# A change to a kernel

A Trainium2 kernel in raw Bass. Each change is traced through the code before it is run; then its result is given, and at the end why.

## The inputs

From the reference program:

~~~python
kernel_name = 'mk_seq_postln_d1_jaxref_r4_c9e7ab'
_drawn_inputs = setup_inputs
def setup_inputs(seed: int=0):
    np.random.seed(seed)
    _w = jnp.asarray
    def _L0_attn_setup():
        import jax, jax.numpy as jnp
        import numpy as np
        B, T, D_MODEL, D_STATE = (8, 512, 256, 64)
        key = jax.random.key(seed)
        ks = jax.random.split(key, 11)
        def lecun(k, shape):
            fan_in = shape[0]
            return jax.random.normal(k, shape, jnp.float32) / jnp.sqrt(jnp.float32(fan_in))
        return {'x': jax.random.normal(ks[0], (B, T, D_MODEL), jnp.float32), 'W_in': lecun(ks[1], (D_MODEL, D_STATE)), 'b_in': jnp.zeros((D_STATE,), jnp.float32), 'W_gate': lecun(ks[2], (D_MODEL, D_MODEL)), 'b_gate': jnp.zeros((D_MODEL,), jnp.float32), 'A': lecun(ks[3], (D_STATE, D_STATE)), 'Bm': lecun(ks[4], (D_STATE, D_STATE)), 'C': lecun(ks[5], (D_MODEL, D_STATE)), 'D': lecun(ks[6], (D_MODEL, D_STATE)), 'W_out': lecun(ks[7], (D_MODEL, D_MODEL)), 'b_out': jnp.zeros((D_MODEL,), jnp.float32)}
    _L0_attn_in = _L0_attn_setup()
    def _L0_ffn_setup():
        import jax, jax.numpy as jnp
        import numpy as np
        def _binarize(w):
            alpha = jax.lax.stop_gradient(jnp.mean(jnp.abs(w), axis=1, keepdims=True))
            bw = alpha * jnp.sign(w)
            return w + jax.lax.stop_gradient(bw - w)
        key = jax.random.key(seed)
        k1, k2, k3, k4, k5 = jax.random.split(key, 5)
        D, H = (256, 1024)
        x = jax.random.normal(k1, (64, 196, D), dtype=jnp.float32)
        w1 = jax.random.normal(k2, (H, D), dtype=jnp.float32) * 0.02
        b1 = jax.random.normal(k3, (H,), dtype=jnp.float32) * 0.02
        w2 = jax.random.normal(k4, (D, H), dtype=jnp.float32) * 0.02
        b2 = jax.random.normal(k5, (D,), dtype=jnp.float32) * 0.02
        return {'x': x, 'w1': w1, 'b1': b1, 'w2': w2, 'b2': b2}
    _L0_ffn_in = _L0_ffn_setup()
    _d = {'L0_attn_x': _L0_attn_in['x'], 'L0_attn_W_in': _L0_attn_in['W_in'], 'L0_attn_b_in': _L0_attn_in['b_in'], 'L0_attn_W_gate': _L0_attn_in['W_gate'], 'L0_attn_b_gate': _L0_attn_in['b_gate'], 'L0_attn_A': _L0_attn_in['A'], 'L0_attn_Bm': _L0_attn_in['Bm'], 'L0_attn_C': _L0_attn_in['C'], 'L0_attn_D': _L0_attn_in['D'], 'L0_attn_W_out': _L0_attn_in['W_out'], 'L0_attn_b_out': _L0_attn_in['b_out'], 'L0_ffn_w1': _L0_ffn_in['w1'], 'L0_ffn_b1': _L0_ffn_in['b1'], 'L0_ffn_w2': _L0_ffn_in['w2'], 'L0_ffn_b2': _L0_ffn_in['b2']}
    _x0 = _d['L0_attn_x']
    _d['L0_attn_x'] = jax.random.normal(jax.random.fold_in(jax.random.key(seed), 1), (2, 4096, 256), dtype=_x0.dtype)
    del _x0
    return _d
def setup_inputs(seed=0):
    import zlib
    import numpy as np
    out = dict(_drawn_inputs(seed))
    spreads = {'L0_attn_b_in': (0.0, 0.52), 'L0_attn_b_gate': (0.0, 0.727), 'L0_attn_b_out': (0.0, 0.1)}
    factors = {'L0_ffn_b1': 8.0, 'L0_ffn_b2': 2.923}
    for name, (base, spread) in spreads.items():
        noise = np.random.default_rng([zlib.crc32(name.encode()), seed]).standard_normal(out[name].shape)
        drawn = base * np.exp(spread * noise) if base else spread * noise
        out[name] = jnp.asarray(drawn.astype(out[name].dtype))
    for name, factor in factors.items():
        out[name] = (out[name] * factor).astype(out[name].dtype)
    return out
~~~

## The kernel

This version passes the check below. Parts that the changes do not touch are left out, as marked.

~~~python
from contextlib import ExitStack
import concourse.bass as bass
from concourse import mybir
F32 = mybir.dt.float32
F16 = mybir.dt.float16
F32R = mybir.dt.float32r
I32 = mybir.dt.int32
ALU = mybir.AluOpType
ACT = mybir.ActivationFunctionType
AX = mybir.AxisListType
P = 128
STEPS = 4
RING = 3
WARM = 40
LN_EPS = 1e-5
# ... lines 16 to 19 left out
def gated_rnn_ffn(nc, x, W_in, b_in, W_gate, b_gate, A, Bm, C, D, W_out, b_out, w1, b1, w2, b2, out):
    BATCH, T, DM = x.shape
    NS = A.shape[0]
    H = w1.shape[0]
    KD = DM // P
    HC = H // P
    CHUNKS = P // BATCH
    L = T // CHUNKS
    NB = L // STEPS
    N = STEPS * P
    T0 = L - WARM
    B0 = T0 // STEPS
    LATE = 5
    GATED = NB - LATE
# ... lines 34 to 38 left out
    out_rows = out.rearrange("b (c s) d -> (b c) s d", s=L)
    with ExitStack() as ctx:
        def sb(name, shape, dt=F32):
            return ctx.enter_context(nc.sbuf_tensor(name, shape, dt))
        def sem(name):
            return ctx.enter_context(nc.semaphore(name))
        xT = sb("xT", [P, NB, KD, N])
        gT = sb("gT", [P, NB, KD, N])
        hu = sb("hu", [P, L + 1, P])
        with nc.sbuf_tensor("w_in", [P, KD, P], F32) as w_in:
            pass
        cd_lo = sb("cd_lo", [P, DM], F32R)
# ... lines 51 to 54 left out
        cd_hi = sb("cd_hi", [P, DM], F32R)
        w1s = sb("w1s", [P, KD, H], F16)
# ... lines 57 to 59 left out
        b1_col = sb("b1_col", [P, HC])
        alpha1 = sb("alpha1", [P, HC])
        alpha2 = sb("alpha2", [P, KD])
        alpha2_row = sb("alpha2_row", [P, DM])
        half_b_out = sb("half_b_out", [P, DM])
        b2_row = sb("b2_row", [P, DM])
        ident = sb("ident", [P, P])
# ... lines 67 to 83 stand in the diff
                nc.sbuf_tensor("w_gate_lo", [P, KD, DM], F32R) as w_gate_lo:
            pass
# ... lines 86 to 92 stand in the diff
        s_wrec = sem("recurrence_weights_in")
# ... lines 94 to 134 left out
        s_hulo = sem("hu_lo_ready")
        s_ymm = sem("y_product")
        s_t = sem("gated_y_ready")
        s_ys = sem("ys_ready")
        s_yhi = sem("ys_hi_ready")
        s_ylo = sem("ys_lo_ready")
        s_wsplit = sem("w_out_parts_ready")
# ... lines 142 to 152 stand in the diff
        s_xlo = sem("x1_lo_ready")
        s_x1b = sem("residual_ready")
        s_f1 = sem("hidden_product")
        s_gelu = sem("gelu_ready")
# ... lines 157 to 169 stand in the diff
            "p b (h s k r) -> p b h s k r", h=2, s=STEPS, k=KD)
        STAGED = 4
        w1_stage = gT[:, NB - 2:NB].rearrange("p b k n -> p (b k n)").rearrange("p (j d) -> p j d", d=DM)
        w2_stage = gT[:, NB - STAGED:NB - 2].rearrange("p b k n -> p (b k n)").rearrange("p (k h) -> p k h", k=KD)
# ... lines 174 to 190 left out
        hid_scale = small[:, 13:14]
# ... lines 192 to 198 stand in the diff
            eng.wait_ge(s_const, 3)
        block = ctx.enter_context(nc.Block())
        @block.sync
        def _(sp):
            for s in range(STEPS):
                sp.dma_start(xrow_buf(0)[:, s, :], x_rows[:, T0 + s, :]).then_inc(s_x0[s], 16)
            for o in range(1, RING):
                sp.dma_start(xrow_buf(o), x_rows[:, T0 + o * STEPS:T0 + (o + 1) * STEPS, :]).then_inc(s_xin[o], 16)
# ... lines 207 to 211 left out
            for o in range(NB - B0 - 1, NB):
                block_o = (B0 + o) % NB
                sp.wait_ge(s_xt, (o - RING + 1) * STEPS)
                sp.dma_start(xrow_buf(o % RING), x_rows[:, block_o * STEPS:(block_o + 1) * STEPS, :]
                             ).then_inc(s_xin[o % RING], 16)
            sp.dma_start(w1_stage, w1.rearrange("(p j) d -> p j d", j=HC)).then_inc(s_w12, 16)
            sp.dma_start(w2_stage, w2.rearrange("(k p) h -> p k h", p=P)).then_inc(s_w12, 16)
# ... lines 219 to 238 stand in the diff
            pool.memset(ident[:, :], 0.0).then_inc(s_ident, 1)
# ... lines 240 to 245 stand in the diff
                               pattern=[[-1, P]], channel_multiplier=1).then_inc(s_const, 1)
# ... lines 247 to 251 left out
            pool.dma_start(b1_col[:, :], b1.rearrange("(p j) -> p j", j=HC)).then_inc(s_wc, 16)
# ... lines 253 to 264 left out
            def hu_low(n, half):
                apart(pool)
                pool.wait_ge(s_huhi, n * 2 + (half + 1 - 2 * WHOLE_Y))
                pool.tensor_tensor(hu_lo[HALVES[half], :, :], beside(n, half), hu_hi[HALVES[half], :, :].bitcast(F32),
                                   ALU.subtract).then_inc(s_hulo, 1)
            def mix(n):
                for m in range(KD):
# ... lines 272 to 351 stand in the diff
            act.dma_start(b_in_col[NS:P, :], b_in.rearrange("(s a) -> s a", a=1)).then_inc(s_bin, 16)
# ... lines 353 to 364 left out
            def gate(j, m):
                act.wait_ge(s_gmm, j * KD + m + 1)
                nc.scalar.activation(gT[:, j, m, :], bank[m][:, :], ACT.Sigmoid,
                                     bias=b_gate_col[:, m:m + 1]).then_inc(s_g, 1)
# ... lines 369 to 397 left out
            def ys_high(n, m, first=False):
                act.wait_ge(s_ys, n * KD + m + 1)
                if m == 0 and not first:
                    act.wait_ge(s_omm, n * 2)
                nc.scalar.activation(ys_hi[:, m, :], gT[:, n, m, :], ACT.Copy).then_inc(s_yhi, 1)
            def x1_hi(n, pair):
                act.wait_ge(s_x1t, n * 2 + pair + 1)
# ... lines 405 to 435 stand in the diff
                if n == GATED + 2:
                    for m in range(KD):
                        ys_high(0, m, first=True)
            for pair in range(2):
                x1_hi(0, pair)
            nc.scalar.activation(small[0:1, 29:30], ident[0:1, 0:1], ACT.Gelu)
# ... lines 442 to 453 stand in the diff
                for k in range(KD):
                    done = nc.tensor.transpose(bank[s][:, k * P:(k + 1) * P],
                                               xrow_buf(slot)[:, s, k * P:(k + 1) * P], ident[:, :])
                done.then_inc(s_xt, 1)
            def u_part(o, j, half, k):
                if k == 0:
                    pe.wait_ge(s_xtr, o * STEPS + 2 * half + 2)
                done = nc.tensor.matmul(bank[4 + half][:, 0:N // 2], w_in[:, k, :],
# ... lines 462 to 621 left out
            with pe.If(differ):
                with pe.Fori(0, CHUNKS) as r:
                    with pe.Fori(0, L // 2) as j:
                        for s in range(2):
                            pe.wait_ge(s_rh, r * (L + 1) + j * 2 + s + 1)
                            scan_step(j * 2 + s, s, s_rscan)
            def whole_y_products(n):
                pe.wait_ge(s_shift, n * STEPS + STEPS)
                for m in range(KD):
                    if n > 0:
                        pe.wait_ge(s_t, n * KD - KD + m + 1)
# ... lines 633 to 648 stand in the diff
                    pe.wait_ge(s_xlo, n * 2 - 1 + pair)
                for e in range(2):
                    tile = 2 * pair + e
                    rows = slice(tile * P, (tile + 1) * P)
                    parts = [(ys, w, k) for k in range(KD)
                             for ys, w in ((ys_hi[:, k, rows], w_out_hi), (ys_hi[:, k, rows], w_out_lo),
                                           (ys_lo[:, k, rows], w_out_hi))]
                    for i, (ys, w, k) in enumerate(parts):
                        done = nc.tensor.matmul(bank[6 + pair][:, e * DM:(e + 1) * DM], ys, w[:, k, :],
                                                start=(i == 0), stop=(i == len(parts) - 1))
                done.then_inc(s_omm, 1)
            def x1_transposes(n, pair):
                pe.wait_ge(s_x1, n * 2 + pair + 1)
                for e in range(2):
                    for k in range(KD):
                        at = (e * KD + k) * P
                        done = nc.tensor.transpose(bank[6 + pair][:, at:at + P],
# ... lines 666 to 678 stand in the diff
            def ffn_out(n, c, first=False):
# ... lines 680 to 686 stand in the diff
                                                w2s[:, c, :], start=(c == 0 and part == 0 and tile % 2 == 0),
                                                stop=(c == HC - 1 and part == 1 and tile % 2 == 1))
                done.then_inc(s_f2, 1)
# ... lines 690 to 707 stand in the diff
            gate_block(GATED + 2, gate_product)
            gate_block(GATED + 3, gate_product)
            for pair in range(2):
                out_products(0, pair, first=True)
            whole_y_products(1)
# ... lines 713 to 719 stand in the diff
            with pe.Fori(1, NB - 2) as i:
                iteration(i, True, True)
            iteration(NB - 2, False, True)
# ... lines 723 to 725 left out
        def _(dve):
# ... lines 727 to 810 left out
            def keep_x(j):
                dve.wait_ge(s_g, j * KD + KD)
                nc.vector.scalar_tensor_tensor(
                    out=xT[:, j].rearrange("p k n -> p (k n)"), in0=gT[:, j].rearrange("p k n -> p (k n)"),
                    scalar=-1.0, in1=xT[:, j].rearrange("p k n -> p (k n)"), op0=ALU.add,
                    op1=ALU.mult)
# ... lines 817 to 868 left out
            with dve.If(differ):
                nc.vector.tensor_copy(guess, end_state).then_inc(s_rh, 1)
                with dve.Fori(1, CHUNKS) as r:
                    dve.wait_ge(s_rh, r * (L + 1))
                    nc.vector.tensor_copy(guess, end_state).then_inc(s_rh, 1)
                dve.wait_ge(s_rh, CHUNKS * (L + 1))
            nc.vector.tensor_copy(small[:, 31:32], inv_scale).then_inc(s_done, 1)
# ... lines 876 to 922 stand in the diff
                    out=x1T[:, n, 1, 2 * pair:2 * pair + 2].rearrange("p s k r -> p (s k r)"),
                    in0=bank[6 + pair][:, :], scalar=X_SCALE,
                    in1=x1T[:, n, 0, 2 * pair:2 * pair + 2].rearrange("p s k r -> p (s k r)"),
# ... lines 926 to 1021 stand in the diff
                        dve.wait_ge(s_shift, step)
                    nc.vector.tensor_copy(hu[0:NS, step, :], hu[0:NS, step + 1, :]).then_inc(s_shift, 1)
# ... lines 1024 to 1086 stand in the diff
    import numpy as _np
# ... lines 1088 to 1097 left out
    args.append(nc.dram_tensor("out_rows", shape, _mybir.dt.float32, kind="ExternalOutput").ap())
# ... lines 1099 to 1101 left out
~~~

## The check

Each version is built for the chip and then run in the instruction-level simulator with its race detector on. The run must end, and the outputs must be finite and agree with the reference within bounds. A version can fail by a data race, a semaphore race, a deadlock, NaN or inf, wrong values, a read of memory that it has not written, or a refusal by the build. The simulator fills memory that was never written with NaN and refuses most reads of bytes that still belong to an earlier tile. The race detector takes semaphore waits and drains, with what follows from them, as order. Queue order serves between TensorE's matmuls and transposes, except in the row-tile case below; on another engine it does not order a compute instruction's write after an earlier compute instruction's read, whatever the distance. It also counts as data races, when nothing orders them, two engines on one PSUM bank and 32-partition quadrant, reads included; two matmuls from different row tiles of one tiling mode into one bank and quadrant; and two Pool instructions in which different Q7 cores both read or both write the same 16 partitions, the cores being counted from each operand's start partition. A wait on an engine's compute instruction covers its earlier compute instructions. Most reads of SBUF or PSUM bytes last written under another tensor's name are refused, padding included.

## Change 1, to the kernel above

~~~diff
--- before.py
+++ after.py
@@ -67,17 +67,15 @@
         ident16 = sb("ident16", [P, P], F16)
         small = sb("small", [P, 32])
         neg_half = sb("neg_half", [P, STEPS])
+        neg_one = sb("neg_one", [P, STEPS])
+        eps = sb("eps", [P, STEPS])
         flag_i = sb("flag_i", [1, 1], I32)
         with nc.sbuf_tensor("xg_hi", [P, 2, KD, N], F32R) as xg_hi, nc.sbuf_tensor("xg_lo", [P, 2, KD, N], F32R) as xg_lo:
             pass
-        g32 = sb("g32", [P, 2, N])
-        with nc.sbuf_tensor("fin", [P, STEPS, DM], F32) as fin:
-            pass
+        x_load = sb("x_load", [P, STEPS, DM])
         hu_hi = sb("hu_hi", [P, STEPS, P], F32R)
         hu_lo = sb("hu_lo", [P, STEPS, P], F32R)
         ys_hi = sb("ys_hi", [P, KD, N], F32R)
-        with nc.sbuf_tensor("x_load", [P, STEPS, DM], F32) as x_load:
-            pass
         ys_lo = sb("ys_lo", [P, KD, N], F32R)
         x1_rows = sb("x1_rows", [P, STEPS, DM])
         with nc.sbuf_tensor("w_gate_hi", [P, KD, DM], F32R) as w_gate_hi, \
@@ -86,7 +84,9 @@
         hid = sb("hid", [P, 3, 2, N], F16)
         stats = sb("stats", [P, 2, STEPS, 6])
         moments = sb("moments", [P, 2, STEPS, 2])
-        rstd = sb("rstd", [P, 2, STEPS])
+        rstd1 = sb("rstd1", [P, STEPS])
+        rstd2 = sb("rstd2", [P, NB, STEPS])
+        shift2 = sb("shift2", [P, NB, STEPS])
         bank = [ctx.enter_context(nc.psum_tensor(f"bank{i}", [P, N], F32)) for i in range(8)]
         s_win = sem("w_in_in")
         s_bin = sem("b_in_in")
@@ -142,11 +142,15 @@
         s_omm = sem("out_product")
         s_xl = sem("x_reloaded")
         s_xb = sem("x_plus_bias_ready")
-        s_ln = sem("norm_chain")
-        s_v1 = sem("first_variance_ready")
+        s_sum1 = sem("first_sum_ready")
+        s_sp1 = sem("first_spread_ready")
+        s_v1 = sem("first_moments_ready")
+        s_e1 = sem("first_variance_with_eps")
         s_rs1 = sem("first_rstd_ready")
-        s_v2 = sem("second_variance_ready")
-        s_rs2 = sem("second_rstd_ready")
+        s_sp2 = sem("second_spread_ready")
+        s_v2 = sem("second_moments_ready")
+        s_e2 = sem("second_norm_steps")
+        s_rs2 = sem("second_scale_and_shift_ready")
         s_x1 = sem("x1_ready")
         s_x1t = sem("x1_transposed")
         s_xhi = sem("x1_hi_ready")
@@ -157,13 +161,16 @@
         s_hhi = sem("hidden_hi_ready")
         s_hlo = sem("hidden_lo_ready")
         s_f2 = sem("ffn_product")
-        s_fin = sem("ffn_sum_ready")
+        s_scaled = sem("ffn_scaled")
         s_r2 = sem("ffn_residual_ready")
         s_or = sem("out_ready")
+        s_or_last = sem("last_out_ready")
         s_st = sem("out_stored")
         cd_t = hid[:, 2].rearrange("p a n -> p (a n)").bitcast(F32)[:, 0:DM]
         def xrow_buf(slot):
             return gT[:, slot].rearrange("p k n -> p (k n)").rearrange("p (s d) -> p s d", d=DM)
+        def pair_of(which):
+            return bank[which][:, :].rearrange("p (e d) -> p e d", d=DM)
         def rows_of(buf, n):
             return buf[:, n].rearrange("p k n -> p (k n)").rearrange("p (s d) -> p s d", d=DM)
         x1T = xT[:, :, :, :].rearrange("p b k n -> p b (k n)").bitcast(F16).rearrange(
@@ -192,7 +199,9 @@
         bound_pow = small[:, 14:15]
         abs_b1 = small[:, 16:16 + HC]
         HALVES = (slice(0, NS), slice(NS, P))
-        WHOLE_Y = 3
+        WHOLE_Y = 2
+        HIDDEN_BANKS = (3, 4, 5)
+        Y_BANK = 2
         def beside(n, half):
             return hu[HALVES[half], bass.ds(n * STEPS + (1 - half), STEPS), :]
         def apart(eng):
@@ -219,20 +228,21 @@
             sp.wait_ge(s_gmm, (GATED + 1) * KD)
             sp.dma_start(x_load[:, :, :], x_rows[:, 0:STEPS, :]).then_inc(s_xl, 16)
             for n in range(1, 4):
-                sp.wait_ge(s_omm, n * 2)
+                sp.wait_ge(s_sum1, n * 2)
                 sp.dma_start(x_load[:, :, :], x_rows[:, n * STEPS:(n + 1) * STEPS, :]).then_inc(s_xl, 16)
             with sp.Fori(0, NB - 4) as i:
                 sp.wait_ge(s_or, i + 1)
                 sp.dma_start(out_rows[:, bass.ds(i * STEPS, STEPS), :], rows_of(gT, i)).then_inc(s_st, 16)
-                sp.wait_ge(s_omm, i * 2 + 8)
+                sp.wait_ge(s_sum1, i * 2 + 8)
                 sp.dma_start(x_load[:, :, :], x_rows[:, bass.ds((i + 4) * STEPS, STEPS), :]).then_inc(s_xl, 16)
             for n in range(NB - 4, NB - 1):
                 sp.wait_ge(s_or, n + 1)
                 sp.dma_start(out_rows[:, n * STEPS:(n + 1) * STEPS, :], rows_of(gT, n)).then_inc(s_st, 16)
-            for done, pair in enumerate((1, 0)):
-                sp.wait_ge(s_or, NB + done)
-                at = L - STEPS + 2 * pair
-                sp.dma_start(out_rows[:, at:at + 2, :], rows_of(gT, NB - 1)[:, 2 * pair:2 * pair + 2, :]).then_inc(s_st, 16)
+            at = L - STEPS
+            sp.wait_ge(s_or_last, 1)
+            sp.dma_start(out_rows[:, at + 2:at + 4, :], rows_of(gT, NB - 1)[:, 2:4, :]).then_inc(s_st, 16)
+            sp.wait_ge(s_or, NB)
+            sp.dma_start(out_rows[:, at:at + 2, :], rows_of(gT, NB - 1)[:, 0:2, :]).then_inc(s_st, 16)
             sp.wait_ge(s_st, 16 * (NB + 1))
         @block.gpsimd
         def _(pool):
@@ -240,6 +250,8 @@
             pool.memset(hu[0:NS, 0, :], 0.0).then_inc(s_h0, 1)
             pool.memset(hu[0:NS, T0, :], 0.0).then_inc(s_h, 1)
             pool.memset(w_in[:, :, 0:NS], 0.0).then_inc(s_h0, 1)
+            pool.memset(neg_one[:, :], -1.0).then_inc(s_e2, 1)
+            pool.memset(eps[:, :], LN_EPS).then_inc(s_e2, 1)
             pool.memset(neg_half[:, :], -0.5).then_inc(s_const, 1)
             pool.wait_ge(s_ident, 1)
             pool.affine_select(out=ident[:, :], in_=ident[:, :], compare_op=ALU.not_equal, fill=1.0, base=0,
@@ -272,80 +284,90 @@
                     apart(pool)
                     pool.wait_ge(s_t, n * KD + m + 1)
                     pool.tensor_tensor(gT[:, n, m, :], gT[:, n, m, :], xT[:, n, m, :], ALU.subtract).then_inc(s_ys, 1)
+            def ys_low(n, m):
+                apart(pool)
+                pool.wait_ge(s_yhi, n * KD + m + 1)
+                pool.tensor_tensor(ys_lo[:, m, :], gT[:, n, m, :], ys_hi[:, m, :].bitcast(F32),
+                                   ALU.subtract).then_inc(s_ylo, 1)
             def add_bias(n):
                 apart(pool)
                 pool.wait_ge(s_xl, n * 16 + 16)
-                pool.tensor_tensor(x1_rows[:, :, :], x_load[:, :, :],
+                pool.tensor_tensor(x_load[:, :, :], x_load[:, :, :],
                                    half_b_out[:, None, :].broadcast_to([P, STEPS, DM]), ALU.add).then_inc(s_xb, 1)
             def residual(n):
                 apart(pool)
                 pool.wait_ge(s_x1, n * 2 + 2)
                 pool.tensor_tensor(rows_of(gT, n), x1_rows[:, :, :],
                                    b2_row[:, None, :].broadcast_to([P, STEPS, DM]), ALU.add).then_inc(s_x1b, 1)
-            def second_sum(n):
-                apart(pool)
-                pool.wait_ge(s_fin, n * 2 + 2)
-                pool.wait_ge(s_x1b, n + 1)
-                pool.tensor_tensor(rows_of(gT, n), fin[:, :, :], rows_of(gT, n), ALU.add).then_inc(s_r2, 1)
             def first_rstd(n, pair):
+                tiles = slice(2 * pair, 2 * pair + 2)
                 apart(pool)
                 pool.wait_ge(s_v1, n * 2 + pair + 1)
-                pool.tensor_tensor(rstd[:, 0, 2 * pair:2 * pair + 2], rstd[:, 0, 2 * pair:2 * pair + 2],
-                                   neg_half[:, 0:2], ALU.pow).then_inc(s_rs1, 1)
-            def second_rstd(n):
+                pool.tensor_tensor(rstd1[:, tiles], moments[:, 0, tiles, 1], eps[:, tiles], ALU.add).then_inc(s_e1, 1)
                 apart(pool)
-                pool.wait_ge(s_v2, n + 1)
-                pool.tensor_tensor(rstd[:, 1, :], rstd[:, 1, :], neg_half[:, :], ALU.pow).then_inc(s_rs2, 1)
-            def iteration(n, stage_y, stage_a, final, split_next=False):
+                pool.wait_ge(s_e1, n * 2 + pair + 1)
+                pool.tensor_tensor(rstd1[:, tiles], rstd1[:, tiles], neg_half[:, tiles], ALU.pow).then_inc(s_rs1, 1)
+            def second_rstd(n, tiles, moments_done, steps_done):
+                apart(pool)
+                pool.wait_ge(s_v2, moments_done)
+                pool.tensor_tensor(rstd2[:, n, tiles], moments[:, 1, tiles, 1], eps[:, tiles], ALU.add)
+                pool.tensor_tensor(shift2[:, n, tiles], moments[:, 1, tiles, 0], neg_one[:, tiles],
+                                   ALU.mult).then_inc(s_e2, 1)
+                apart(pool)
+                pool.wait_ge(s_e2, steps_done + 1)
+                pool.tensor_tensor(rstd2[:, n, tiles], rstd2[:, n, tiles], neg_half[:, tiles], ALU.pow).then_inc(s_e2, 1)
+                apart(pool)
+                pool.wait_ge(s_e2, steps_done + 2)
+                pool.tensor_tensor(shift2[:, n, tiles], shift2[:, n, tiles], rstd2[:, n, tiles],
+                                   ALU.mult).then_inc(s_rs2, 1)
+            ALL_TILES = slice(0, STEPS)
+            def iteration(n, stage_y, stage_a, final):
                 if stage_y:
-                    mix(n + 2)
-                if final:
-                    second_sum(n - 1)
-                if split_next:
-                    hu_low(n + 3, 0)
-                if stage_a:
-                    first_rstd(n + 1, 0)
-                if split_next:
                     apart(pool)
-                    pool.wait_ge(s_rs1, n * 2 + 3)
-                    hu_low(n + 3, 1)
+                    pool.wait_ge(s_xb, n + 2)
+                    hu_low(n + 2, 0)
+                    apart(pool)
+                    pool.wait_ge(s_hulo, n * 2 + 1)
+                    hu_low(n + 2, 1)
                     apart(pool)
                     pool.wait_ge(s_hulo, n * 2 + 2)
                 if stage_a:
-                    first_rstd(n + 1, 1)
+                    for pair in range(2):
+                        first_rstd(n + 1, pair)
+                if final:
+                    second_rstd(n - 1, ALL_TILES, n, n * 2)
+                if stage_y:
+                    mix(n + 2)
+                if stage_a:
                     residual(n + 1)
-                if final:
-                    second_rstd(n - 1)
                 if stage_y:
-                    apart(pool)
-                    pool.wait_ge(s_x1t, n * 2 + 4)
-                    pool.wait_ge(s_x1b, n + 2)
+                    for m in range(KD):
+                        ys_low(n + 2, m)
                     add_bias(n + 2)
             pool.wait_ge(s_const, 3)
             pool.wait_ge(s_done, 1)
             pool.wait_ge(s_hb, 1)
             add_bias(0)
             mix(0)
+            for m in range(KD):
+                ys_low(0, m)
             for pair in range(2):
                 first_rstd(0, pair)
             mix(1)
-            pool.wait_ge(s_x1t, 2)
-            pool.wait_ge(s_x1b, 1)
+            residual(0)
             add_bias(1)
-            iteration(0, True, True, False, split_next=True)
-            with pool.Fori(1, NB - 3) as i:
-                iteration(i, True, True, True, split_next=True)
-            iteration(NB - 3, True, True, True)
+            apart(pool)
+            pool.wait_ge(s_omm, 2)
+            for m in range(KD):
+                ys_low(1, m)
+            pool.wait_ge(s_ylo, 2 * KD)
+            iteration(0, True, True, False)
+            with pool.Fori(1, NB - 2) as i:
+                iteration(i, True, True, True)
             iteration(NB - 2, False, True, True)
             iteration(NB - 1, False, False, True)
-            pool.wait_ge(s_fin, NB * 2 - 1)
-            pool.wait_ge(s_x1b, NB)
-            last = rows_of(gT, NB - 1)
-            pool.tensor_tensor(last[:, 0:2, :], fin[:, 0:2, :], last[:, 0:2, :], ALU.add).then_inc(s_r2, 1)
-            for done, pair in enumerate((1, 0)):
-                tiles = slice(2 * pair, 2 * pair + 2)
-                pool.wait_ge(s_v2, NB + done)
-                pool.tensor_tensor(rstd[:, 1, tiles], rstd[:, 1, tiles], neg_half[:, 0:2], ALU.pow).then_inc(s_rs2, 1)
+            second_rstd(NB - 1, slice(0, 2), NB, NB * 2)
+            second_rstd(NB - 1, slice(2, 4), NB + 1, NB * 2 + 2)
         @block.scalar
         def _(act):
             act.dma_start(w_in[:, :, NS:P], W_in.rearrange("(k p) s -> p k s", p=P)).then_inc(s_win, 16)
@@ -405,31 +427,43 @@
                 nc.scalar.activation(
                     x1T[:, n, 0, 2 * pair:2 * pair + 2].rearrange("p s k r -> p (s k r)"),
                     bank[6 + pair][:, :], ACT.Copy, scale=X_SCALE).then_inc(s_xhi, 1)
-            def hu_high(n, half, first):
-                if half == 0 and not first:
-                    act.wait_ge(s_r2, n - 3)
+            def hu_high(n, half):
+                if half == 0:
+                    act.wait_ge(s_ymm, n * KD)
                 nc.scalar.activation(hu_hi[HALVES[half], :, :], beside(n, half), ACT.Copy).then_inc(s_huhi, 1)
-            def iteration(n, stage_y, stage_a, split_next=False, first=False):
+            def hidden_gelu(n, c):
+                which = HIDDEN_BANKS[c % 3]
+                act.wait_ge(s_f1, n * HC + c + 1)
+                nc.scalar.activation(bank[which][:, :], bank[which][:, :], ACT.Gelu, bias=b1_col[:, c:c + 1],
+                                     scale=alpha1[:, c:c + 1]).then_inc(s_gelu, 1)
+            def hidden_hi(n, c, first=False):
+                act.wait_ge(s_gelu, n * HC + c + 1)
+                if not (first and c < 3):
+                    act.wait_ge(s_f2, n * HC + c - 2 if c >= 3 else n * HC + (-1, 0, -2)[c])
+                nc.scalar.activation(hid[:, c % 3, 0, :], bank[HIDDEN_BANKS[c % 3]][:, :], ACT.Copy,
+                                     scale=hid_scale[:, 0:1]).then_inc(s_hhi, 1)
+            def second_norm(n, tiles):
+                for t in tiles:
+                    done = nc.scalar.activation(rows_of(gT, n)[:, t, :], rows_of(gT, n)[:, t, :], ACT.Identity,
+                                                bias=shift2[:, n, t:t + 1], scale=rstd2[:, n, t:t + 1])
+                return done
+            def iteration(n, stage_y, stage_a, store, first=False):
                 for c in range(HC):
-                    act.wait_ge(s_f1, n * HC + c + 1)
-                    if not (first and c < 2):
-                        act.wait_ge(s_hlo, n * HC + c - 1)
-                    nc.scalar.activation(g32[:, c % 2, :], bank[4 + c % 2][:, :], ACT.Gelu, bias=b1_col[:, c:c + 1],
-                                         scale=alpha1[:, c:c + 1]).then_inc(s_gelu, 1)
-                    act.wait_ge(s_gelu, n * HC + c + 1)
-                    if not (first and c < 3):
-                        act.wait_ge(s_f2, n * HC + c - 2 if c >= 3 else n * HC + (-1, 0, 0)[c])
-                    nc.scalar.activation(hid[:, c % 3, 0, :], g32[:, c % 2, :], ACT.Copy,
-                                         scale=hid_scale[:, 0:1]).then_inc(s_hhi, 1)
-                    if split_next and c in (2, 3):
-                        if c == 2 and not first:
-                            act.wait_ge(s_ymm, n * KD + 3 * KD)
-                        hu_high(n + 3, c - 2, first)
-                    if stage_a and c in (5, 6):
-                        x1_hi(n + 1, c - 5)
-                if stage_y:
-                    for m in range(KD):
-                        ys_high(n + 2, m)
+                    if stage_a and c == 6:
+                        x1_hi(n + 1, 0)
+                    hidden_gelu(n, c)
+                    hidden_hi(n, c, first)
+                    if stage_y and c < 2:
+                        hu_high(n + 2, c)
+                    if store and c == 2:
+                        act.wait_ge(s_rs2, n - 1)
+                        second_norm(n - 2, (0, 1))
+                    if store and c == 3:
+                        second_norm(n - 2, (2, 3)).then_inc(s_or, 1)
+                    if stage_a and c == 6:
+                        x1_hi(n + 1, 1)
+                    if stage_y and c in (6, 7):
+                        ys_high(n + 2, c - 6)
             for n in range(GATED + 2, NB):
                 for m in range(KD):
                     gate(n, m)
@@ -442,12 +476,16 @@
             for m in range(KD):
                 ys_high(1, m)
             act.wait_ge(s_scale, 1)
-            iteration(0, True, True, split_next=True, first=True)
-            with act.Fori(1, NB - 3) as i:
-                iteration(i, True, True, split_next=True)
-            iteration(NB - 3, True, True)
-            iteration(NB - 2, False, True)
-            iteration(NB - 1, False, False)
+            iteration(0, True, True, False, first=True)
+            iteration(1, True, True, False)
+            with act.Fori(2, NB - 2) as i:
+                iteration(i, True, True, True)
+            iteration(NB - 2, False, True, True)
+            iteration(NB - 1, False, False, True)
+            act.wait_ge(s_rs2, NB - 1)
+            second_norm(NB - 2, (0, 1, 2, 3)).then_inc(s_or, 1)
+            act.wait_ge(s_rs2, NB)
+            second_norm(NB - 1, (0, 1)).then_inc(s_or, 1)
         @block.tensor
         def _(pe):
             def transpose_step(o, s, slot):
@@ -633,16 +671,15 @@
                     nc.tensor.matmul(bank[2 + m][:, :], cd_t[:, m * P:(m + 1) * P],
                                      hu[:, bass.ds(n * STEPS, STEPS), :].rearrange("p s r -> p (s r)"),
                                      start=True, stop=True).then_inc(s_ymm, 1)
-            def y_products(n):
+            def y_products(n, m):
                 pe.wait_ge(s_hulo, n * 2 + (2 - 2 * WHOLE_Y))
-                for m in range(KD):
-                    pe.wait_ge(s_t, n * KD - KD + m + 1)
-                    cols = slice(m * P, (m + 1) * P)
-                    parts = ((cd_hi, hu_hi), (cd_lo, hu_hi), (cd_hi, hu_lo))
-                    for i, (w, rows) in enumerate(parts):
-                        done = nc.tensor.matmul(bank[2 + m][:, :], w[:, cols], rows[:, :, :].rearrange("p s r -> p (s r)"),
-                                                start=(i == 0), stop=(i == len(parts) - 1))
-                    done.then_inc(s_ymm, 1)
+                pe.wait_ge(s_t, n * KD + m)
+                cols = slice(m * P, (m + 1) * P)
+                parts = ((cd_hi, hu_hi), (cd_lo, hu_hi), (cd_hi, hu_lo))
+                for i, (w, rows) in enumerate(parts):
+                    done = nc.tensor.matmul(bank[Y_BANK][:, :], w[:, cols], rows[:, :, :].rearrange("p s r -> p (s r)"),
+                                            start=(i == 0), stop=(i == len(parts) - 1))
+                done.then_inc(s_ymm, 1)
             def out_products(n, pair, first=False):
                 pe.wait_ge(s_ylo, n * KD + KD)
                 if not first:
@@ -666,13 +703,16 @@
                                                    x1_rows[:, 2 * pair + e, k * P:(k + 1) * P], ident[:, :])
                 done.then_inc(s_x1t, 1)
             def hidden(n, c, first=False):
+                which = HIDDEN_BANKS[c % 3]
                 if c == 0:
                     pe.wait_ge(s_xlo, n * 2 + 2)
-                if not (first and c < 2):
-                    pe.wait_ge(s_gelu, n * HC + c - 1)
+                if first and c == 0:
+                    pe.wait_ge(s_t, WHOLE_Y * KD)
+                if not (first and c < 3):
+                    pe.wait_ge(s_hlo, n * HC + c - 2 if c >= 3 else n * HC + (-1, 0, -2)[c])
                 for k in range(KD):
                     for part in range(2):
-                        done = nc.tensor.matmul(bank[4 + c % 2][:, :], w1s[:, k, c * P:(c + 1) * P],
+                        done = nc.tensor.matmul(bank[which][:, :], w1s[:, k, c * P:(c + 1) * P],
                                                 x1T[:, n, part, :, k, :],
                                                 start=(k == 0 and part == 0), stop=(k == KD - 1 and part == 1))
                 done.then_inc(s_f1, 1)
@@ -680,7 +720,7 @@
                 pe.wait_ge(s_hlo, n * HC + c + 1)
                 for tile in range(STEPS):
                     if c == 0 and not first and tile % 2 == 0:
-                        pe.wait_ge(s_fin, n * 2 - 1 + tile // 2)
+                        pe.wait_ge(s_r2, n * 2 - 1 + tile // 2)
                     for part in range(2):
                         done = nc.tensor.matmul(bank[tile // 2][:, tile % 2 * DM:(tile % 2 + 1) * DM],
                                                 hid[:, c % 3, part, tile * P:(tile + 1) * P],
@@ -690,18 +730,16 @@
             def iteration(n, stage_y, stage_a, first=False):
                 for c in range(HC):
                     hidden(n, c, first)
-                    if c == 0:
-                        if stage_y and not first:
-                            y_products(n + 2)
-                        if not first:
-                            ffn_out(n - 1, HC - 1)
-                    after = 2 if first else 1
-                    if stage_a and c in (after, after + 1):
-                        out_products(n + 1, c - after)
+                    if c == 0 and not first:
+                        ffn_out(n - 1, HC - 1)
+                    if stage_a and c in (1, 2):
+                        out_products(n + 1, c - 1)
+                    if stage_y and c in (3, 4):
+                        y_products(n + 2, c - 3)
                     if c >= 2:
                         ffn_out(n, c - 2, first)
-                    if stage_a and c in (5, 6):
-                        x1_transposes(n + 1, c - 5)
+                    if stage_a and c in (4, 5):
+                        x1_transposes(n + 1, c - 4)
                 ffn_out(n, HC - 2)
             pe.wait_ge(s_wsplit, 2)
             whole_y_products(0)
@@ -713,7 +751,6 @@
             gate_block(GATED + 4, gate_product)
             for pair in range(2):
                 x1_transposes(0, pair)
-            whole_y_products(2)
             pe.wait_ge(s_wt, 4)
             pe.wait_ge(s_scale, 1)
             iteration(0, True, True, first=True)
@@ -876,47 +913,35 @@
             nc.vector.tensor_copy(small[:, 30:31], inv_scale).then_inc(s_scale, 1)
             def gate_y(n, m):
                 dve.wait_ge(s_ymm, n * KD + m + 1)
-                nc.vector.tensor_tensor(gT[:, n, m, :], bank[2 + m][:, :], gT[:, n, m, :], ALU.mult).then_inc(s_t, 1)
-            def ys_low(n, m):
-                dve.wait_ge(s_yhi, n * KD + m + 1)
-                dve.wait_ge(s_xb, n + 1)
-                nc.vector.tensor_tensor(ys_lo[:, m, :], gT[:, n, m, :], ys_hi[:, m, :].bitcast(F32),
-                                        ALU.subtract).then_inc(s_ylo, 1)
-            PER = 9
+                nc.vector.tensor_tensor(gT[:, n, m, :], bank[Y_BANK][:, :], gT[:, n, m, :], ALU.mult).then_inc(s_t, 1)
+            def whole_y(n, m):
+                dve.wait_ge(s_ymm, n * KD + m + 1)
+                nc.vector.tensor_tensor(gT[:, n, m, :], bank[Y_BANK + m][:, :], gT[:, n, m, :],
+                                        ALU.mult).then_inc(s_t, 1)
             def first_sum(n, pair):
                 dve.wait_ge(s_omm, n * 2 + pair + 1)
                 dve.wait_ge(s_xb, n + 1)
+                nc.vector.scalar_tensor_tensor(out=pair_of(6 + pair), in0=x_load[:, 2 * pair:2 * pair + 2, :], scalar=2.0,
+                                               in1=pair_of(6 + pair), op0=ALU.mult, op1=ALU.add).then_inc(s_sum1, 1)
+            def first_spread(n, pair):
+                dve.wait_ge(s_sum1, n * 2 + pair + 1)
+                for e in range(2):
+                    done = nc.vector.bn_stats(stats[:, 0, 2 * pair + e, :], bank[6 + pair][:, e * DM:(e + 1) * DM])
+                done.then_inc(s_sp1, 1)
+            def first_moments(n, pair):
+                apart(dve)
+                dve.wait_ge(s_sp1, n * 2 + pair + 1)
+                for t in PAIRS[pair]:
+                    done = nc.vector.bn_aggr(moments[:, 0, t, :], stats[:, 0, t, :])
+                done.then_inc(s_v1, 1)
+            def first_norm(n, pair):
+                dve.wait_ge(s_rs1, n * 2 + pair + 1)
                 for e in range(2):
                     t = 2 * pair + e
-                    done = nc.vector.scalar_tensor_tensor(out=x1_rows[:, t, :], in0=x1_rows[:, t, :], scalar=2.0,
-                                                          in1=bank[6 + pair][:, e * DM:(e + 1) * DM], op0=ALU.mult,
-                                                          op1=ALU.add)
-                done.then_inc(s_ln, 1)
-            def spread(which, rows, tiles):
-                for t in tiles:
-                    done = nc.vector.bn_stats(stats[:, which, t, :], rows[:, t, :])
-                done.then_inc(s_ln, 1)
-            def mean_and_variance(which, tiles):
-                for t in tiles:
-                    done = nc.vector.bn_aggr(moments[:, which, t, :], stats[:, which, t, :])
-                done.then_inc(s_ln, 1)
-            def add_eps(which, tiles, done_sem):
-                lo, hi = tiles[0], tiles[-1] + 1
-                nc.vector.tensor_scalar(rstd[:, which, lo:hi], moments[:, which, lo:hi, 1], LN_EPS, None,
-                                        ALU.add).then_inc(done_sem, 1)
-            def normalise(which, rows, tiles, done_sem):
-                for t in tiles:
-                    done = nc.vector.tensor_scalar(rows[:, t, :], rows[:, t, :], moments[:, which, t, 0:1],
-                                                   rstd[:, which, t:t + 1], ALU.subtract, ALU.mult)
-                done.then_inc(done_sem, 1)
+                    done = nc.vector.tensor_scalar(x1_rows[:, t, :], bank[6 + pair][:, e * DM:(e + 1) * DM],
+                                                   moments[:, 0, t, 0:1], rstd1[:, t:t + 1], ALU.subtract, ALU.mult)
+                done.then_inc(s_x1, 1)
             PAIRS = ((0, 1), (2, 3))
-            ALL = (0, 1, 2, 3)
-            def first_norm(n, pair):
-                dve.wait_ge(s_rs1, n * 2 + pair + 1)
-                normalise(0, x1_rows, PAIRS[pair], s_x1)
-            def second_norm(n):
-                dve.wait_ge(s_rs2, n + 1)
-                normalise(1, rows_of(gT, n), ALL, s_or)
             def x1_lo(n, pair):
                 dve.wait_ge(s_xhi, n * 2 + pair + 1)
                 nc.vector.scalar_tensor_tensor(
@@ -926,96 +951,80 @@
                     op0=ALU.mult, op1=ALU.subtract).then_inc(s_xlo, 1)
             def hidden_lo(n, c):
                 dve.wait_ge(s_hhi, n * HC + c + 1)
-                nc.vector.scalar_tensor_tensor(out=hid[:, c % 3, 1, :], in0=g32[:, c % 2, :],
+                nc.vector.scalar_tensor_tensor(out=hid[:, c % 3, 1, :], in0=bank[HIDDEN_BANKS[c % 3]][:, :],
                                                scalar=hid_scale[:, 0:1], in1=hid[:, c % 3, 0, :], op0=ALU.mult,
                                                op1=ALU.subtract).then_inc(s_hlo, 1)
-            def pair_sums(pair):
-                return nc.vector.tensor_tensor(fin[:, 2 * pair:2 * pair + 2, :],
-                                               bank[pair][:, :].rearrange("p (e d) -> p e d", d=DM),
-                                               alpha2_row[:, None, :].broadcast_to([P, 2, DM]), ALU.mult)
-            def ffn_scale(n):
+            def ffn_scale(n, pair):
                 dve.wait_ge(s_f2, n * HC + HC)
-                for pair in range(2):
-                    pair_sums(pair).then_inc(s_fin, 1)
-            def iteration(n, stage_y, stage_a, final, store, base, kept=()):
-                link = base
-                rows2 = rows_of(gT, n - 1) if final else None
-                if store:
-                    second_norm(n - 2)
-                if stage_y:
-                    gate_y(n + 2, 0)
-                if stage_a:
-                    ys_low(n + 1, 0)
-                    ys_low(n + 1, 1)
+                nc.vector.tensor_tensor(pair_of(pair), pair_of(pair),
+                                        alpha2_row[:, None, :].broadcast_to([P, 2, DM]), ALU.mult).then_inc(s_scaled, 1)
+            def second_sum(n, pair):
+                rows = rows_of(gT, n)[:, 2 * pair:2 * pair + 2, :]
+                dve.wait_ge(s_x1b, n + 1)
+                dve.wait_ge(s_scaled, n * 2 + pair + 1)
+                nc.vector.tensor_tensor(rows, pair_of(pair), rows, ALU.add).then_inc(s_r2, 1)
+            def second_spread(n, pair):
+                apart(dve)
+                dve.wait_ge(s_r2, n * 2 + pair + 1)
+                for t in PAIRS[pair]:
+                    done = nc.vector.bn_stats(stats[:, 1, t, :], rows_of(gT, n)[:, t, :])
+                done.then_inc(s_sp2, 1)
+            def second_moments(n):
+                apart(dve)
+                dve.wait_ge(s_sp2, n * 2 + 2)
+                for t in range(STEPS):
+                    done = nc.vector.bn_aggr(moments[:, 1, t, :], stats[:, 1, t, :])
+                done.then_inc(s_v2, 1)
+            def iteration(n, stage_y, stage_a, final, kept=()):
+                if final:
+                    for pair in range(2):
+                        ffn_scale(n - 1, pair)
                 hidden_lo(n, 0)
-                if stage_y:
-                    gate_y(n + 2, 1)
                 if final:
-                    ffn_scale(n - 1)
+                    for pair in range(2):
+                        second_sum(n - 1, pair)
                 hidden_lo(n, 1)
                 if stage_a:
                     first_sum(n + 1, 0)
-                    link += 1
-                    dve.wait_ge(s_ln, link)
-                    spread(0, x1_rows, PAIRS[0])
-                    link += 1
-                    spread0 = link
+                if final:
+                    second_spread(n - 1, 0)
+                if stage_a:
+                    first_spread(n + 1, 0)
+                hidden_lo(n, 2)
+                if final:
+                    second_spread(n - 1, 1)
+                if stage_a:
+                    first_moments(n + 1, 0)
                     first_sum(n + 1, 1)
-                    link += 1
-                    sum1 = link
-                    dve.wait_ge(s_ln, spread0)
-                hidden_lo(n, 2)
+                if final:
+                    second_moments(n - 1)
                 if stage_a:
-                    mean_and_variance(0, PAIRS[0])
-                    link += 1
-                    moments0 = link
-                    dve.wait_ge(s_ln, sum1)
-                    spread(0, x1_rows, PAIRS[1])
-                    link += 1
-                    spread1 = link
-                    dve.wait_ge(s_ln, moments0)
-                    add_eps(0, PAIRS[0], s_v1)
-                if final:
-                    dve.wait_ge(s_r2, n)
-                    spread(1, rows2, PAIRS[0])
-                    link += 1
+                    first_spread(n + 1, 1)
+                for late in kept[:1]:
+                    keep_x(late)
                 hidden_lo(n, 3)
                 if stage_a:
-                    dve.wait_ge(s_ln, spread1)
+                    first_moments(n + 1, 1)
+                    dve.wait_ge(s_x1b, n + 1)
                     first_norm(n + 1, 0)
-                    mean_and_variance(0, PAIRS[1])
-                    link += 1
-                    moments1 = link
-                if final:
-                    spread(1, rows2, PAIRS[1])
-                    link += 1
-                    spread2 = link
-                if stage_a:
-                    dve.wait_ge(s_ln, moments1)
-                    add_eps(0, PAIRS[1], s_v1)
-                if final:
-                    dve.wait_ge(s_ln, spread2)
+                if stage_y:
+                    gate_y(n + 2, 0)
                 hidden_lo(n, 4)
                 if stage_a:
                     first_norm(n + 1, 1)
-                for late in kept[:1]:
+                if stage_y:
+                    gate_y(n + 2, 1)
+                for late in kept[1:2]:
                     keep_x(late)
-                if final:
-                    mean_and_variance(1, ALL)
-                    link += 1
-                    moments2 = link
                 hidden_lo(n, 5)
-                if final:
-                    dve.wait_ge(s_ln, moments2)
-                    add_eps(1, ALL, s_v2)
+                if stage_a:
+                    x1_lo(n + 1, 0)
                 hidden_lo(n, 6)
                 if stage_a:
-                    x1_lo(n + 1, 0)
                     x1_lo(n + 1, 1)
                 hidden_lo(n, 7)
-                for late in kept[1:]:
+                for late in kept[2:]:
                     keep_x(late)
-                return link
             def align(n):
                 for step in range(n * STEPS, (n + 1) * STEPS):
                     if step > 0:
@@ -1024,63 +1033,42 @@
             align(0)
             keep_x(GATED - 1)
             for m in range(KD):
-                gate_y(0, m)
+                whole_y(0, m)
             align(1)
             keep_x(GATED)
-            for m in range(KD):
-                ys_low(0, m)
-            align(2)
             keep_x(GATED + 1)
-            link = 0
             for pair in range(2):
                 first_sum(0, pair)
-                link += 1
-                dve.wait_ge(s_ln, link)
-                spread(0, x1_rows, PAIRS[pair])
-                link += 1
-                dve.wait_ge(s_ln, link)
-                mean_and_variance(0, PAIRS[pair])
-                link += 1
-                dve.wait_ge(s_ln, link)
-                add_eps(0, PAIRS[pair], s_v1)
+                first_spread(0, pair)
+                first_moments(0, pair)
             for pair in range(2):
                 first_norm(0, pair)
             for m in range(KD):
-                gate_y(1, m)
-            dve.wait_ge(s_x1, 2)
-            nc.vector.tensor_tensor(rows_of(gT, 0), x1_rows[:, :, :], b2_row[:, None, :].broadcast_to([P, STEPS, DM]),
-                                    ALU.add).then_inc(s_x1b, 1)
+                whole_y(1, m)
             for pair in range(2):
                 x1_lo(0, pair)
-            at = iteration(0, True, True, False, False, link, kept=(GATED + 2, GATED + 3))
-            at = iteration(1, True, True, True, False, at, kept=(GATED + 4,))
-            with dve.Fori(2, NB - 2) as i:
-                iteration(i, True, True, True, True, i * PER + (at - 2 * PER))
-            at = iteration(NB - 2, False, True, True, True, at + (NB - 4) * PER)
-            at = iteration(NB - 1, False, False, True, True, at)
-            second_norm(NB - 2)
-            link = at
-            last = rows_of(gT, NB - 1)
-            dve.wait_ge(s_f2, NB * HC)
+            iteration(0, True, True, False, kept=(GATED + 2, GATED + 3, GATED + 4))
+            with dve.Fori(1, NB - 2) as i:
+                iteration(i, True, True, True)
+            iteration(NB - 2, False, True, True)
+            iteration(NB - 1, False, False, True)
             for pair in range(2):
-                pair_sums(pair).then_inc(s_fin, 1)
-            dve.wait_ge(s_fin, NB * 2)
-            nc.vector.tensor_tensor(last[:, 2:4, :], fin[:, 2:4, :], last[:, 2:4, :], ALU.add).then_inc(s_ln, 1)
-            dve.wait_ge(s_ln, link + 1)
-            spread(1, last, PAIRS[1])
-            dve.wait_ge(s_r2, NB)
-            spread(1, last, PAIRS[0])
-            dve.wait_ge(s_ln, link + 2)
-            mean_and_variance(1, PAIRS[1])
-            dve.wait_ge(s_ln, link + 3)
-            mean_and_variance(1, PAIRS[0])
-            dve.wait_ge(s_ln, link + 4)
-            add_eps(1, PAIRS[1], s_v2)
-            dve.wait_ge(s_ln, link + 5)
-            add_eps(1, PAIRS[0], s_v2)
-            for done, pair in enumerate((1, 0)):
-                dve.wait_ge(s_rs2, NB + done)
-                normalise(1, last, PAIRS[pair], s_or)
+                ffn_scale(NB - 1, pair)
+            for pair in range(2):
+                second_sum(NB - 1, pair)
+            for pair in range(2):
+                second_spread(NB - 1, pair)
+            for pair in range(2):
+                dve.wait_ge(s_sp2, NB * 2 - 1 + pair)
+                for t in PAIRS[pair]:
+                    done = nc.vector.bn_aggr(moments[:, 1, t, :], stats[:, 1, t, :])
+                done.then_inc(s_v2, 1)
+            dve.wait_ge(s_rs2, NB + 1)
+            for t in PAIRS[1]:
+                row = rows_of(gT, NB - 1)[:, t, :]
+                done = nc.vector.tensor_scalar(row, row, rstd2[:, NB - 1, t:t + 1], shift2[:, NB - 1, t:t + 1],
+                                               ALU.mult, ALU.add)
+            done.then_inc(s_or_last, 1)
 _INS = ['L0_attn_x', 'L0_attn_W_in', 'L0_attn_b_in', 'L0_attn_W_gate', 'L0_attn_b_gate', 'L0_attn_A', 'L0_attn_Bm',
         'L0_attn_C', 'L0_attn_D', 'L0_attn_W_out', 'L0_attn_b_out', 'L0_ffn_w1', 'L0_ffn_b1', 'L0_ffn_w2', 'L0_ffn_b2']
 def kernel(**inputs):
~~~

### Trace

1. The hunks, in order.
   - Allocations: `neg_one`, `eps`, plain `x_load`, `rstd1`, `rstd2`, `shift2` come in; `g32`, `fin`, `rstd` go.
   - Semaphores: `s_ln`, `s_fin` go; `s_sum1`, `s_sp1`, `s_e1`, `s_sp2`, `s_e2`, `s_scaled`, `s_or_last` come in. `pair_of` is added.
   - Constants: `WHOLE_Y` becomes 2; `HIDDEN_BANKS` is 3, 4, 5; `Y_BANK` is 2.
   - SP: x reloads wait on `s_sum1`; the last store waits on `s_or_last` and then `s_or`.
   - Pool: two memsets on `s_e2`; `ys_low` moves here; bias is added in place in `x_load`; `first_rstd` and `second_rstd` take over the eps add and the shift; the iteration order is new.
   - ACT: Gelu in place in PSUM, `hu_high` two blocks ahead, `second_norm` moved here.
   - PE: y products one half at a time in bank 2; hidden on three banks; waits on `s_r2` and `s_hlo`.
   - DVE: sums in PSUM, bn_stats and bn_aggr, a new iteration order, a new tail.

2. Is `eps` or `neg_one` read before it is written? Both memsets precede `pool.memset(neg_half[:, :], -0.5).then_inc(s_const, 1)` on Pool, and `pool.wait_ge(s_const, 3)` comes before any use. A wait on a compute instruction covers that engine's earlier compute instructions, so this closes.

3. Counts of `s_e2`. The memsets give 2. `second_rstd(0, ALL_TILES, 1, 2)` adds 1 to reach 3, waits for 3, pow makes 4, waits for 4. The next call has `steps_done` 4. After blocks 0 to NB-2 the count is 2 + 2(NB-1) = 2NB, which is the `NB * 2` passed to the tail call. The second tail call passes 2NB+2. These agree. `s_v2` counts one per block to NB-1, then NB and NB+1 in the tail, matching the arguments.

4. Startup order: can it deadlock? `hu_high(2, 0)` waits for `s_ymm` 4, met by `whole_y_products(0)` and `(1)`. `hu_low(2, 0)` waits for `s_huhi` 2·2+(1-4) = 1. `y_products(2, 0)` at c = 3 waits for `s_hulo` 2 and `s_t` 4. Pool's `mix(1)` needs `whole_y(1)`, which DVE issues after `first_norm(0)`, which needs only the `first_rstd(0)` that Pool issues before `mix(1)`. `add_bias(1)` needs the reload after `s_sum1` 2. No cycle appears.

5. PSUM banks. Bank 2: `y_products(n, m)` waits for `s_t` n·KD+m, so the previous `gate_y` has read it. Banks 0 and 1: `ffn_out(n, 0)` waits for `s_r2` 2n-1 and 2n, incremented by `second_sum`, which follows `ffn_scale`. Banks 3 to 5: `hidden` at c waits for `s_hlo` three uses back; for c = 0 the offset -1 is chunk 6, which used bank 3, for c = 1 the offset 0 is chunk 7 on bank 4, for c = 2 the offset -2 is chunk 5 on bank 5. First use of bank 3 waits for `s_t` 4, after `whole_y` read it. Gelu, Copy and `hidden_lo` on one bank are chained by `s_gelu`, `s_hhi`. The in-place PSUM operands are fp32, and the Trainium skill's PSUM page allows 4-byte writes by ScalarE and VectorE; each DVE instruction has one PSUM tensor input.

6. `rstd1` and `moments[:, 0]`. Pool's `first_rstd(n+1)` waits for `s_v1` from DVE `first_moments(n+1)`, issued after `first_norm(n)`, so the reuse of `rstd1` is covered. DVE's next write of `moments[:, 0]` follows `first_norm`'s wait on `s_rs1`, after Pool's read. `x1_rows` is guarded by `dve.wait_ge(s_x1b, n + 1)`, that is `residual(n)`.

7. `moments[:, 1]` now has a Pool reader: `pool.tensor_tensor(rstd2[:, n, tiles], moments[:, 1, tiles, 1], eps[:, tiles], ALU.add)` and the `shift2` product after it. There is one slot for all blocks, and DVE writes it in `second_moments`. What orders DVE's write for block b after Pool's read for block b-1? `second_moments` itself waits only on `apart` and `s_sp2`, a DVE semaphore.
   Middle trip, DVE iteration n = 10: it writes block 9; Pool read block 8 in its iteration 9. `first_sum(11, 0)` comes earlier in DVE's trip and waits for `s_xb` 12, incremented by `add_bias(11)` at the end of Pool iteration 9, after `second_rstd(8)`. Covered.

8. The same at n = NB-1. `iteration(NB - 1, False, False, True)` has no `first_sum`, so no wait on `s_xb`. DVE writes `moments[:, 1]` for block NB-2; Pool reads block NB-3 there in its iteration NB-2, after both `first_rstd(NB-1, pair)` calls. DVE's waits up to the write:
   - `s_rs1` 2NB, in iteration NB-2, covers `first_rstd(NB-1, 1)`, which Pool issues just before `second_rstd(NB-3)`.
   - `s_x1b`: `second_sum(NB-2)` asks for NB-1, which is `residual(NB-2)` in Pool iteration NB-3. Too early.
   - `s_f2`, `s_scaled`, `s_r2`, `s_sp2`: PE and DVE.
   - `s_hhi` for chunks 0 to 2 of block NB-1, from ACT.

9. Could ACT or PE carry the order across? ACT waits for `s_rs2` n-1 = NB-2, the completion of `second_rstd(NB-3)`, in iteration NB-1 only at c = 2, after `hidden_hi(NB-1, 2)`. The first DVE wait which that reaches is `hidden_lo(NB-1, 3)`, but `second_moments` is issued between `hidden_lo(n, 2)` and `hidden_lo(n, 3)`. In iteration NB-2 ACT waited only for NB-3, block NB-4. PE's last Pool waits are `s_ylo` for block NB-1, from Pool iteration NB-3. Nothing is left: Pool's reads of block NB-3's moments and DVE's bn_aggr write of the same bytes are unordered.

10. The tail repeats it. DVE's last bn_aggr into `moments[:, 1]` waits for `s_sp2`; `second_sum(NB-1)` waited for `s_x1b` NB, which is `residual(NB-1)` in Pool iteration NB-2, before `second_rstd(NB-2)`. ACT waits for `s_rs2` NB-1 only after its last iteration, and DVE's own `s_rs2` wait comes after the writes. Block NB-2's moments are again overwritten with no order after Pool's read.

11. Weighing. Timing probably keeps values right, since Pool runs its read well before DVE gets there, so wrong values are not the likely symptom. The engines are independent, as the Trainium skill's overview says, synchronised only through semaphores, and here, between Pool and DVE, the detector can count only such order. Both write-after-read gaps are present on every schedule, at the ends where `first_sum` falls away. No build refusal, deadlock or unwritten read turned up on the printed lines. The forecast is a data race on `moments[:, 1]` between Pool and DVE.

Verdict before the run: it fails with a data race (chance of passing: 9 in 100).

### Result

The version failed with a data race.

~~~text
RaceCondition: Single-core race (core 0)
WRITE(moments) without proper synchronization with prior op READ(moments) which is Pool instruction #274, but this WRITE is only synchronized with Pool instructions through #273.
Prior Instruction I-458 :  PL TensorTensor wait:S[second_moments_ready]>=14 out=[dt.float32@rstd2_set+52:[[64, 128], [1, 4]]] in=[dt.float32@moments_set+9:[[16, 128], [2, 4]], dt.float32@eps_set:[[4, 128], [1, 4]]] op=AluOpType.add 
Current Instruction I-3909 : DVE BNStatsAggregate wait:S[second_spread_ready]>=30 out=[dt.float32@moments_set+8:[[16, 128], [1, 2]]] in=[dt.float32@stats_set+24:[[48, 128], [1, 6]]] 
~~~

## Trying a fix

Steps 8 and 9 found it: NB is 16. The Pool read waiting for `second_moments_ready` 14 is `second_rstd(13)`; the DVE write waiting for `second_spread_ready` 30 is `second_moments(14)`, in iteration 15. Step 10's tail needs the same cure: a wait on `s_rs2`.

~~~diff
--- before.py
+++ after.py
@@ -998,4 +998,6 @@
                     first_sum(n + 1, 1)
                 if final:
+                    if not stage_a:
+                        dve.wait_ge(s_rs2, n - 1)
                     second_moments(n - 1)
                 if stage_a:
@@ -1059,4 +1061,5 @@
             for pair in range(2):
                 second_spread(NB - 1, pair)
+            dve.wait_ge(s_rs2, NB - 1)
             for pair in range(2):
                 dve.wait_ge(s_sp2, NB * 2 - 1 + pair)
~~~

`s_rs2` reaches 14 after `second_rstd(13)` and 15 after `second_rstd(14)`, so each wait covers Pool's reads of the slot about to be overwritten. Both need moments that DVE has already issued, and Pool's waits ahead of them need nothing that DVE issues later, so no cycle forms. Later increments follow `s_v2` increments placed after these waits, hence no semaphore race. Earlier blocks keep their `s_xb` order. The remaining risk is a second fault in the new tail, reached only now. Chance of passing: 85 in 100.

The patched version passed the check.

The run shows no race, deadlock or wrong value under the simulator; the patched version was not run on a chip. The patch cures the fault, though neither hunk was tested alone. Each wait lasts until the `pow` and the last product of `second_rstd`, somewhat longer than the reads of `moments`; `s_e2`, incremented after the two reads, would release DVE earlier. The patch takes back nothing of the change.

## Why change 1 failed

The stated check and the Trainium skill's overview page give the rule: another engine's read must be ordered by semaphores before the bytes are overwritten. Before the change DVE itself read `moments[:, 1]`, in `add_eps` and `normalise`, and Pool touched only `rstd`, so no order across engines was needed there. A chip is exposed too: its engines are unsynchronized, so a late Pool would read the next block's moments, though how often is not run.

The trace in hindsight. The forecast was right, by the reported cause. Step 8 decided it, with `s_rs1` at 2NB reaching only `first_rstd`, and step 9 rightly closed the ACT and PE paths. The first run stopped at step 8's gap and did not reach the tail gap of step 10, which the code alone shows; the patched version orders both. Its passing run also bears out, under the simulator, the findings of steps 4 and 5 that no deadlock and no bank conflict arises. Step 11's "Timing probably keeps values right" was a guess that no run tested.

To carry over. When the reader of a reused buffer moves to another engine, find which wait orders the next overwrite after that read, and repeat the search in the last iterations and the tail, where a stage flag can drop the instruction that carried it.
